# A change to a kernel

A Trainium2 kernel in raw Bass. Each change is traced through the code before it is run; then its result is given, and at the end why.

## The inputs

The reference program's inputs, by name, type and shape:

~~~text
L0_attn_a_x: float32 [2, 1024, 128]
L0_attn_a_w_attn: float32 [128, 384]
L0_attn_a_w_proj: float32 [128, 128]
L0_attn_a_lambda_q1: float32 [4]
L0_attn_a_lambda_q2: float32 [4]
L0_attn_a_lambda_k1: float32 [4]
L0_attn_a_lambda_k2: float32 [4]
L0_attn_a_gamma: float32 [8]
L0_attn_b_Wq: float32 [128, 1024]
L0_attn_b_bq: float32 [1024]
L0_attn_b_Wk: float32 [128, 1024]
L0_attn_b_bk: float32 [1024]
L0_attn_b_Wv: float32 [128, 1024]
L0_attn_b_bv: float32 [1024]
L0_attn_b_Wo: float32 [1024, 128]
L0_attn_b_bo: float32 [128]
L0_ffn_W: float32 [128, 128]
L0_ffn_Wp: float32 [32, 128]
L0_ffn_bp: float32 [32]
L0_ffn_sim: float32 [32, 4]
L0_ffn_temp: float32 [1]
L0_ffn_Wd0: float32 [1, 128]
L0_ffn_Wu0: float32 [128, 1]
L0_ffn_Wd1: float32 [2, 128]
L0_ffn_Wu1: float32 [128, 2]
L0_ffn_Wd2: float32 [4, 128]
L0_ffn_Wu2: float32 [128, 4]
L0_ffn_Wd3: float32 [8, 128]
L0_ffn_Wu3: float32 [128, 8]
~~~

## The kernel

This version passes the check below. Parts that the changes do not touch are left out, as marked.

~~~python
from contextlib import ExitStack
import concourse.bass as bass
from concourse import mybir
F32 = mybir.dt.float32
BF16 = mybir.dt.bfloat16
ALU = mybir.AluOpType
ACT = mybir.ActivationFunctionType
X = mybir.AxisListType.X
P = 128
D = 128
BATCH = 2
T = 1024
NT = T // P
TILES = BATCH * NT
EPS = 1e-5
NEG = -1e30
BIG = 3e38
LAMBDA_INIT = 0.2
A_HD = 4
A_V = 8
GROUPS = 8
TERM_Q = (0, 0, 1, 0, 1, 2)
TERM_K = (0, 1, 0, 2, 1, 0)
M_ROW = len(TERM_Q) * A_HD
H = 16
C = 64
HID = H * C
JB = 4
CHUNKS = C // JB
POOL_HEADS = 5
P_RING = 4
EV_RING = 2
NORM_AT = 3
QKV_AT = (5, 6, 8)
TAKE_AT = (6, 7, 9)
MAX_AT = (8, 10, 11)
PROJ = 32
E = 4
R_PAD = 8
CLAMP_MAX = 4.605170185988092
FT = 4
class Count:
    def __init__(self, sem, per, first=0):
        self.sem, self.per, self.first, self.n = sem, per, first, 0
    def at(self, it, k):
        return it * self.per + (self.first + k)
    def next(self, it):
        self.n += 1
        return self.at(it, self.n)
    def check(self):
        assert self.n == self.per, (self.sem, self.n, self.per)
def phase_a1(nc, x_all, w, ident, rows_q, rows_k, v_nat, pw):
    S = TILES // FT
    with ExitStack() as ctx:
        sb = lambda n, s, d=F32: ctx.enter_context(nc.sbuf_tensor("a1_" + n, s, d))
        sem = lambda n, per: Count(ctx.enter_context(nc.semaphore("a1_" + n)), per)
        xn = sb("xn", [P, FT, D])
        sq = sb("sq", [P, FT, D])
        st = sb("st", [P, 4, FT])
        xnT = sb("xnT", [P, FT * P])
        res = sb("res", [P, FT * P])
        ps_t = ctx.enter_context(nc.psum_tensor("a1_ps_t", [P, FT * P], F32))
        ps = ctx.enter_context(nc.psum_tensor("a1_ps", [P, 3, FT * P], F32))
        dve_step = sem("dve_step", 19)
        rstd_ready = sem("rstd_ready", 1)
        xnT_psum = sem("xnT_psum", 1)
        xnT_ready = sem("xnT_ready", 1)
        qkv_psum = sem("qkv_psum", 3)
        block = ctx.enter_context(nc.Block())
        @block.vector
        def _(dve):
            with dve.Fori(0, S) as s:
                layernorm(nc, dve, dve_step, x_all[:, bass.ds(s * FT, FT), :], xn, sq, st, rstd_ready, s)
                for i, rows in enumerate((rows_q, rows_k)):
                    dve.wait_ge(qkv_psum.sem, qkv_psum.at(s, i + 1))
                    nc.vector.tensor_scalar(res[:], ps[:, i, :], 1.0 / A_HD if i == 0 else 1.0, None, ALU.mult).then_inc(dve_step.sem, 1)
                    dve.wait_ge(dve_step.sem, dve_step.next(s))
                    for part in range(3):
                        dst = rows[:, part, bass.ds(s * FT * P, FT * P)]
                        nc.vector.tensor_copy(dst, res[:]).then_inc(dve_step.sem, 1)
                        dve.wait_ge(dve_step.sem, dve_step.next(s))
                        if part < 2:
                            nc.vector.tensor_tensor(res[:], res[:], dst, ALU.subtract).then_inc(dve_step.sem, 1)
                            dve.wait_ge(dve_step.sem, dve_step.next(s))
                dve.wait_ge(qkv_psum.sem, qkv_psum.at(s, 3))
                nc.vector.tensor_copy(v_nat[:, bass.ds(s * FT, FT), :], ps[:, 2, :].rearrange("p (n d) -> p n d", n=FT)).then_inc(dve_step.sem, 1)
                dve.wait_ge(dve_step.sem, dve_step.next(s))
            dve_step.check()
        @block.gpsimd
        def _(pool):
            with pool.Fori(0, S) as s:
                pool.wait_ge(dve_step.sem, dve_step.at(s, 5))
                nc.gpsimd.tensor_tensor(st[:, 3, :], st[:, 2, :], pw[:, 0:FT], ALU.pow).then_inc(rstd_ready.sem, 1)
        @block.scalar
        def _(act):
            with act.Fori(0, S) as s:
                act.wait_ge(xnT_psum.sem, xnT_psum.at(s, 1))
                nc.scalar.copy(xnT[:], ps_t[:]).then_inc(xnT_ready.sem, 1)
        @block.tensor
        def _(pe):
            with pe.Fori(0, S) as s:
                pe.wait_ge(dve_step.sem, dve_step.at(s, 6))
                for n in range(FT):
                    last = nc.tensor.transpose(ps_t[:, n * P:(n + 1) * P], xn[:, n, :], ident[:])
                last.then_inc(xnT_psum.sem, 1)
                pe.wait_ge(xnT_ready.sem, xnT_ready.at(s, 1))
                for i in range(2):
                    nc.tensor.matmul(ps[:, i, :], w[:, i * D:(i + 1) * D], xnT[:], start=True, stop=True).then_inc(qkv_psum.sem, 1)
                for n in range(FT):
                    last = nc.tensor.matmul(ps[:, 2, n * P:(n + 1) * P], xnT[:, n * P:(n + 1) * P], w[:, 2 * D:3 * D],
                                            start=True, stop=True)
                last.then_inc(qkv_psum.sem, 1)
def layernorm(nc, dve, dve_step, x, xn, sq, st, rstd_ready, s):
    n = xn.shape[1]
    bc = lambda i: st[:, i, :].unsqueeze(2).broadcast_to([P, n, D])
    nc.vector.tensor_reduce(st[:, 0, :], x, X, ALU.add).then_inc(dve_step.sem, 1)
    dve.wait_ge(dve_step.sem, dve_step.next(s))
    nc.vector.scalar_tensor_tensor(xn[:], bc(0), -1.0 / D, x, ALU.mult, ALU.add).then_inc(dve_step.sem, 1)
    dve.wait_ge(dve_step.sem, dve_step.next(s))
    nc.vector.tensor_tensor(sq[:], xn[:], xn[:], ALU.mult).then_inc(dve_step.sem, 1)
    dve.wait_ge(dve_step.sem, dve_step.next(s))
    nc.vector.tensor_reduce(st[:, 1, :], sq[:], X, ALU.add).then_inc(dve_step.sem, 1)
    dve.wait_ge(dve_step.sem, dve_step.next(s))
    nc.vector.tensor_scalar(st[:, 2, :], st[:, 1, :], 1.0 / D, EPS, ALU.mult, ALU.add).then_inc(dve_step.sem, 1)
    dve.wait_ge(dve_step.sem, dve_step.next(s))
    dve.wait_ge(rstd_ready.sem, rstd_ready.at(s, 1))
    nc.vector.tensor_tensor(xn[:], xn[:], bc(3), ALU.mult).then_inc(dve_step.sem, 1)
    dve.wait_ge(dve_step.sem, dve_step.next(s))
def phase_a2(nc, rows_q, rows_k, v_nat, att, k):
    with ExitStack() as ctx:
        sb = lambda n, s, d=F32: ctx.enter_context(nc.sbuf_tensor("a2_" + n, s, d))
        sem = lambda n, per, first=0: Count(ctx.enter_context(nc.semaphore("a2_" + n)), per, first)
# ... lines 133 to 141 left out
        ps = ctx.enter_context(nc.psum_tensor("a2_ps", [P, 8, 512], F32))
# ... lines 143 to 146 left out
        units = [(t, (0, 1, 2, 3)) for t in range(4)] + [(t, hh) for t in range(4, NT) for hh in ((0, 1), (2, 3))]
        sc_psum = sem("sc_psum", len(units))
        max_done = sem("max_done", len(units))
        steps = [(sbk, hh) for sbk in range(NT) for hh in range(4)]
        st_psum = sem("st_psum", len(steps))
        exp_done = sem("exp_done", len(steps))
        av_done = sem("av_done", len(steps), 1)
        o_copied = sem("o_copied", 1)
        oT_psum = sem("oT_psum", 1)
        v1_ready = sem("v1_ready", 1)
        block = ctx.enter_context(nc.Block())
        def base(u):
            return 4 * (u % 2)
        @block.gpsimd
        def _(pool):
            nc.gpsimd.memset(mrows[:], 0.0).then_inc(ready.sem, 1)
            nc.gpsimd.memset(v1[:, :, :, A_V + 1:], 0.0)
            nc.gpsimd.memset(v1[:, :, :, 0:A_V], 0.0)
            nc.gpsimd.memset(v1[:, :, :, A_V:A_V + 1], 1.0).then_inc(ready.sem, 1)
        @block.tensor
        def _(pe):
            pe.wait_ge(ready.sem, 2)
            pe.sem_inc(av_done.sem, 1)
            with pe.Fori(0, BATCH) as b, pe.Fori(0, GROUPS) as g:
                it = b * GROUPS + g
                def spread(sel, rows, bank, stop):
                    for half in range(2):
                        for part in range(3):
                            last = nc.tensor.matmul(ps[:, bank + half, :], sel[:, part, bass.ds(g * P, P)],
                                                    rows[:, part, bass.ds(b * T + half * 512, 512)],
                                                    start=part == 0, stop=stop and part == 2)
                    return last
                pe.wait_ge(dve_step.sem, dve_step.at(it, 0))
                spread(k["sel_q"], rows_q, 0, True).then_inc(rows_psum.sem, 1)
                spread(k["sel_k"], rows_k, 2, True).then_inc(rows_psum.sem, 1)
                pe.wait_ge(rows_sb.sem, rows_sb.at(it, 2))
                for u, (t, heads) in enumerate(units):
                    if u >= 2:
                        pe.wait_ge(max_done.sem, max_done.at(it, u - 1))
                    n = (t + 1) * P
                    for i, hh in enumerate(heads):
                        r = slice(32 * hh, 32 * hh + 32)
                        bank = base(u) + i * (4 // len(heads))
                        for c in range(0, n, 512):
                            w = min(512, n - c)
                            nc.tensor.matmul(ps[:, bank + c // 512, 0:w], rq[r, t * P:(t + 1) * P], rk[r, c:c + w],
                                             start=True, stop=c + w < n)
                        c = t * P
                        last = nc.tensor.matmul(ps[:, bank + c // 512, c % 512:c % 512 + P], k["ident_b"][:], k["mask"][:],
                                                start=False, stop=True)
                    last.then_inc(sc_psum.sem, 1)
                pe.wait_ge(dve_step.sem, dve_step.at(it, 5))
# ... lines 199 to 205 left out
                LAG = 3
                def values(n):
                    sbk, hh = steps[n]
                    pe.wait_ge(exp_done.sem, exp_done.at(it, n + 1))
                    t0 = sbk * P
                    for lo, hi in ((0, 512), (512, T)):
                        lo = max(lo, t0)
                        if lo < hi:
                            last = nc.tensor.matmul(ps[32 * hh:32 * hh + 32, 6 + lo // 512, lo % 512:(hi - 1) % 512 + 1],
                                                    v1[:, sbk, hh // 2, :], ex[:, n % 4, lo - t0:hi - t0],
                                                    start=sbk == 0, stop=sbk == (3 if hi == 512 else NT - 1))
                    last.then_inc(av_done.sem, 1)
                for n, (sbk, hh) in enumerate(steps):
                    if n >= 3:
                        pe.wait_ge(exp_done.sem, exp_done.at(it, n - 2))
# ... lines 221 to 223 left out
                    for c in range(0, width, 512):
                        w = min(512, width - c)
                        last = nc.tensor.matmul(ps[:, bank + c // 512, 0:w], rk[r, sbk * P:(sbk + 1) * P],
                                                rq[r, sbk * P + c:sbk * P + c + w], start=True, stop=c > 0)
                        if c == 0:
                            last = nc.tensor.matmul(ps[:, bank, 0:P], k["ident_b"][:], k["mask_t"][:], start=False, stop=True)
                    last.then_inc(st_psum.sem, 1)
                    if n >= LAG:
                        values(n - LAG)
                for n in range(len(steps) - LAG, len(steps)):
                    values(n)
                pe.wait_ge(o_copied.sem, o_copied.at(it, 1))
# ... lines 236 to 239 left out
        def _(act):
            with act.Fori(0, BATCH) as b, act.Fori(0, GROUPS) as g:
                it = b * GROUPS + g
                flat = lambda lo: ps[:, lo:lo + 2, :].rearrange("p a b -> p (a b)")
                act.wait_ge(rows_psum.sem, rows_psum.at(it, 1))
                nc.scalar.copy(rq[:], flat(0)).then_inc(rows_sb.sem, 1)
                act.wait_ge(rows_psum.sem, rows_psum.at(it, 2))
                nc.scalar.activation(rk[:], flat(2), ACT.Identity, bias=k["one_rows"][:]).then_inc(rows_sb.sem, 1)
                act.wait_ge(rows_psum.sem, rows_psum.at(it, 3))
                nc.scalar.copy(rq[:], flat(0)).then_inc(rows_sb.sem, 1)
                for n, (sbk, hh) in enumerate(steps):
                    act.wait_ge(st_psum.sem, st_psum.at(it, n + 1))
                    if n >= 4:
                        act.wait_ge(av_done.sem, av_done.at(it, n - 3))
                    width = T - sbk * P
                    nc.scalar.activation(ex[:, n % 4, 0:width], flat(2 * (n % 3))[:, 0:width], ACT.Exp).then_inc(exp_done.sem, 1)
                act.wait_ge(av_done.sem, av_done.at(it, len(steps)))
                nc.scalar.copy(o_sb[:], flat(6)).then_inc(o_copied.sem, 1)
        @block.vector
        def _(dve):
            dve.wait_ge(ready.sem, 2)
            dve.sem_inc(dve_step.sem, 1)
            with dve.Fori(0, BATCH) as b, dve.Fori(0, GROUPS) as g:
                it = b * GROUPS + g
                dve.wait_ge(av_done.sem, av_done.at(it, 0))
                nc.vector.tensor_copy(
                    v1[:, :, :, 0:A_V],
                    v_nat[:, bass.ds(b * NT, NT), bass.ds(g * 2 * A_V, 2 * A_V)].rearrange("p n (v c) -> p n v c", v=2)).then_inc(v1_ready.sem, 1)
                for u, (t, heads) in enumerate(units):
                    dve.wait_ge(sc_psum.sem, sc_psum.at(it, u + 1))
                    n = (t + 1) * P
                    src = ps[:, base(u):base(u) + 4, :].rearrange("p (h a) c -> p h (a c)", h=len(heads))[:, :, 0:n]
                    nc.vector.tensor_reduce(negm[:, t, heads[0]:heads[-1] + 1], src, X, ALU.max, negate=True).then_inc(max_done.sem, 1)
                dve.wait_ge(max_done.sem, max_done.at(it, len(units)))
                for part in range(3):
                    dst = mrows[:].rearrange("p n (h r) -> p n h r", h=4)[:, :, :, M_ROW + part]
                    nc.vector.tensor_copy(dst, negm[:]).then_inc(dve_step.sem, 1)
                    dve.wait_ge(dve_step.sem, dve_step.next(it))
                    if part < 2:
                        nc.vector.tensor_tensor(negm[:], negm[:], dst, ALU.subtract).then_inc(dve_step.sem, 1)
                        dve.wait_ge(dve_step.sem, dve_step.next(it))
                dve.wait_ge(oT_psum.sem, oT_psum.at(it, 1))
                o4 = ps[:, 0:2, :].rearrange("p a (n h c) -> p (a n) h c", n=4, h=4)
                nc.vector.reciprocal(rd[:], o4[:, :, :, A_V]).then_inc(dve_step.sem, 1)
                dve.wait_ge(dve_step.sem, dve_step.next(it))
                sub1 = rd[:].rearrange("p n (v s) -> p n v s", s=2)[:, :, :, 1]
                nc.vector.tensor_scalar(sub1, sub1, k["lam"][:], None, ALU.mult).then_inc(dve_step.sem, 1)
                dve.wait_ge(dve_step.sem, dve_step.next(it))
                for n in range(0, NT, 2):
                    nc.vector.tensor_tensor(oh[:, n:n + 2], o4[:, n:n + 2, :, 0:A_V],
                                            rd[:, n:n + 2].unsqueeze(3).broadcast_to([P, 2, 4, A_V]), ALU.mult).then_inc(dve_step.sem, 1)
                    dve.wait_ge(dve_step.sem, dve_step.next(it))
                oh5 = oh[:].rearrange("p n (v s) c -> p n v s c", s=2)
                dst = att[:, bass.ds(b * NT, NT), bass.ds(g * 2 * A_V, 2 * A_V)].rearrange("p n (v c) -> p n v c", v=2)
                nc.vector.tensor_tensor(dst, oh5[:, :, :, 0, :], oh5[:, :, :, 1, :], ALU.subtract).then_inc(dve_step.sem, 1)
                dve.wait_ge(dve_step.sem, dve_step.next(it))
            dve_step.check()
def phase_a3(nc, x_all, att, w_proj, ident, gamma8, pw):
    S = TILES // FT
    HV = D // A_V
    with ExitStack() as ctx:
        sb = lambda n, s, d=F32: ctx.enter_context(nc.sbuf_tensor("a3_" + n, s, d))
        sem = lambda n, per: Count(ctx.enter_context(nc.semaphore("a3_" + n)), per)
# ... lines 303 to 306 left out
        ps_t = ctx.enter_context(nc.psum_tensor("a3_ps_t", [P, FT * P], F32))
        ps_o = ctx.enter_context(nc.psum_tensor("a3_ps_o", [P, FT, D], F32))
# ... lines 309 to 315 left out
        def _(dve):
            with dve.Fori(0, S) as s:
                a = att[:, bass.ds(s * FT, FT), :].rearrange("p n (h c) -> p (n h) c", c=A_V)
                nc.vector.tensor_tensor(sq[:], a, a, ALU.mult).then_inc(dve_step.sem, 1)
                dve.wait_ge(dve_step.sem, dve_step.next(s))
                nc.vector.tensor_reduce(ms[:, 0, :], sq[:], X, ALU.add).then_inc(dve_step.sem, 1)
                dve.wait_ge(dve_step.sem, dve_step.next(s))
                nc.vector.tensor_scalar(ms[:, 1, :], ms[:, 0, :], 1.0 / A_V, EPS, ALU.mult, ALU.add).then_inc(dve_step.sem, 1)
                dve.wait_ge(dve_step.sem, dve_step.next(s))
                dve.wait_ge(rms_ready.sem, rms_ready.at(s, 1))
                nc.vector.tensor_tensor(nrm[:], a, ms[:, 2, :].unsqueeze(2).broadcast_to([P, FT * HV, A_V]), ALU.mult).then_inc(dve_step.sem, 1)
                dve.wait_ge(dve_step.sem, dve_step.next(s))
                nc.vector.tensor_tensor(nrm[:], nrm[:], gamma8[:].unsqueeze(1).broadcast_to([P, FT * HV, A_V]), ALU.mult).then_inc(dve_step.sem, 1)
                dve.wait_ge(dve_step.sem, dve_step.next(s))
                dve.wait_ge(o_psum.sem, o_psum.at(s, 1))
                xs = x_all[:, bass.ds(s * FT, FT), :]
                nc.vector.tensor_tensor(xs, ps_o[:], xs, ALU.add).then_inc(dve_step.sem, 1)
                dve.wait_ge(dve_step.sem, dve_step.next(s))
            dve_step.check()
        @block.gpsimd
        def _(pool):
            with pool.Fori(0, S) as s:
                pool.wait_ge(dve_step.sem, dve_step.at(s, 3))
                nc.gpsimd.tensor_tensor(ms[:, 2, :], ms[:, 1, :], pw[:, 0:FT * HV], ALU.pow).then_inc(rms_ready.sem, 1)
        @block.scalar
        def _(act):
            with act.Fori(0, S) as s:
                act.wait_ge(nT_psum.sem, nT_psum.at(s, 1))
                nc.scalar.copy(nT[:], ps_t[:]).then_inc(nT_ready.sem, 1)
        @block.tensor
        def _(pe):
            with pe.Fori(0, S) as s:
                pe.wait_ge(dve_step.sem, dve_step.at(s, 5))
                for n in range(FT):
                    last = nc.tensor.transpose(ps_t[:, n * P:(n + 1) * P],
                                               nrm[:, n * HV:(n + 1) * HV, :].rearrange("p h c -> p (h c)"), ident[:])
                last.then_inc(nT_psum.sem, 1)
                pe.wait_ge(nT_ready.sem, nT_ready.at(s, 1))
                for n in range(FT):
                    last = nc.tensor.matmul(ps_o[:, n, :], nT[:, n * P:(n + 1) * P], w_proj[:], start=True, stop=True)
                last.then_inc(o_psum.sem, 1)
def phase_f(nc, tag, x_all, k, out_dram):
    S = TILES // FT
    with ExitStack() as ctx:
        sb = lambda n, s, d=F32: ctx.enter_context(nc.sbuf_tensor(f"{tag}_{n}", s, d))
        sem = lambda n, per: Count(ctx.enter_context(nc.semaphore(f"{tag}_{n}")), per)
# ... lines 362 to 371 left out
        psum = lambda n, s: ctx.enter_context(nc.psum_tensor(f"{tag}_{n}", s, F32))
# ... lines 373 to 388 left out
        stored = ctx.enter_context(nc.semaphore(f"{tag}_stored"))
        block = ctx.enter_context(nc.Block())
        @block.vector
        def _(dve):
            with dve.Fori(0, S) as s:
# ... lines 394 to 397 left out
                dve.wait_ge(p_psum.sem, p_psum.at(s, 1))
                nc.vector.tensor_scalar(pr[:, 0, :], ps_p[:], k["bp"][:], None, ALU.add).then_inc(dve_step.sem, 1)
                dve.wait_ge(dve_step.sem, dve_step.next(s))
                nc.vector.tensor_tensor(pr[:, 1, :], pr[:, 0, :], pr[:, 0, :], ALU.mult).then_inc(dve_step.sem, 1)
# ... lines 402 to 416 left out
                dve.wait_ge(exp_done.sem, exp_done.at(s, 1))
                nc.vector.tensor_reduce(row(3), g[:, 2], X, ALU.add).then_inc(dve_step.sem, 1)
                dve.wait_ge(dve_step.sem, dve_step.next(s))
                nc.vector.reciprocal(row(4), row(3)).then_inc(dve_step.sem, 1)
# ... lines 421 to 440 left out
                dve.wait_ge(o_psum.sem, o_psum.at(s, 1))
                nc.vector.tensor_tensor(xs, ps_o[:], xs, ALU.add).then_inc(dve_step.sem, 1)
                dve.wait_ge(dve_step.sem, dve_step.next(s))
            dve_step.check()
        @block.gpsimd
        def _(pool):
            with pool.Fori(0, S) as s:
                pool.wait_ge(dve_step.sem, dve_step.at(s, 5))
                nc.gpsimd.tensor_tensor(st[:, 3, :], st[:, 2, :], k["pw"][:, 0:FT], ALU.pow).then_inc(rstd_ready.sem, 1)
                pool.wait_ge(dve_step.sem, dve_step.at(s, 9))
                nc.gpsimd.tensor_tensor(r1[:, 7, :], lg[:, :, E], k["ph"][:, 0:FT], ALU.pow).then_inc(rstd_ready.sem, 1)
        @block.scalar
        def _(act):
            with act.Fori(0, S) as s:
                act.wait_ge(xnT_psum.sem, xnT_psum.at(s, 1))
                nc.scalar.copy(xnT[:], ps_t[:]).then_inc(xnT_ready.sem, 1)
                act.wait_ge(dve_step.sem, dve_step.at(s, 14))
                nc.scalar.activation(g[:, 2], g[:, 1], ACT.Exp).then_inc(exp_done.sem, 1)
                act.wait_ge(dT_psum.sem, dT_psum.at(s, 1))
                nc.scalar.copy(downT[:], ps_dT[:]).then_inc(dT_ready.sem, 1)
        @block.tensor
        def _(pe):
            with pe.Fori(0, S) as s:
                tile = lambda n: slice(n * P, (n + 1) * P)
                pe.wait_ge(dve_step.sem, dve_step.at(s, 6))
                for n in range(FT):
                    last = nc.tensor.transpose(ps_t[:, tile(n)], xn[:, n, :], k["ident"][:])
                last.then_inc(xnT_psum.sem, 1)
                pe.wait_ge(xnT_ready.sem, xnT_ready.at(s, 1))
                nc.tensor.matmul(ps_p[:], k["wpT"][:], xnT[:], start=True, stop=True).then_inc(p_psum.sem, 1)
                for n in range(FT):
                    nc.tensor.matmul(ps_d[:, n, :], xnT[:, tile(n)], k["wdT"][:], start=True, stop=True)
                pe.wait_ge(dve_step.sem, dve_step.at(s, 8))
                for n in range(FT):
                    nc.tensor.matmul(ps_l[:, n, 0:E], pr[:, 0, tile(n)], k["simn"][:], start=True, stop=True)
                    last = nc.tensor.matmul(ps_l[:, n, E:E + 1], pr[:, 1, tile(n)], k["ones32"][:, 0:1], start=True, stop=True)
                last.then_inc(l_psum.sem, 1)
                pe.wait_ge(dve_step.sem, dve_step.at(s, 24))
                for n in range(FT):
                    last = nc.tensor.transpose(ps_dT[:, tile(n)], down[:, n].rearrange("p e r -> p (e r)"), k["ident"][:])
                last.then_inc(dT_psum.sem, 1)
                pe.wait_ge(dT_ready.sem, dT_ready.at(s, 1))
                for n in range(FT):
                    nc.tensor.matmul(ps_o[:, n, :], xnT[:, tile(n)], k["wT"][:], start=True, stop=False)
                    last = nc.tensor.matmul(ps_o[:, n, :], downT[:, tile(n)], k["wu"][:], start=False, stop=True)
                last.then_inc(o_psum.sem, 1)
        if out_dram is not None:
            @block.sync
            def _(sp):
                for s in range(S):
                    sp.wait_ge(dve_step.sem, (s + 1) * dve_step.per)
                    sp.dma_start(out_dram[:, s * FT:(s + 1) * FT, :], x_all[:, s * FT:(s + 1) * FT, :]).then_inc(stored, 16)
                sp.wait_ge(stored, 16 * S)
def phase_b(nc, x_all, k):
    with ExitStack() as ctx:
        sb = lambda n, s, d=F32: ctx.enter_context(nc.sbuf_tensor("b_" + n, s, d))
        sem = lambda n, per: Count(ctx.enter_context(nc.semaphore("b_" + n)), per)
        xn = sb("xn", [P, 1, D])
        sq = sb("sq", [P, 1, D])
        st = sb("st", [P, 4, 1])
        xnT = sb("xnT", [P, P])
        q = sb("q", [P, 2, H, C])
        key = sb("key", [P, 2, H, C])
        val = sb("val", [P, 2, H, C])
        m = sb("m", [P, 2, H, C])
        kmin = sb("kmin", [P, H, C])
        o = sb("o", [P, H, C])
        osum = sb("osum", [P, 1, D])
        p_ring = sb("p_ring", [P, P_RING, H * JB * C])
        ev_ring = sb("ev_ring", [P, EV_RING, H * JB * C])
        oT = sb("oT", [P, HID])
        acc = ctx.enter_context(nc.psum_tensor("b_acc", [P, 4, H, C // 2], F32))
        stage = ctx.enter_context(nc.psum_tensor("b_stage", [P, 4, 512], F32))
        xn_step = sem("xn_step", 6)
        m_step = sem("m_step", 5)
        o_step = sem("o_step", 4)
        x_step = sem("x_step", 2)
        rstd_ready = sem("rstd_ready", 1)
        xnT_psum = sem("xnT_psum", 1)
        xnT_ready = sem("xnT_ready", 1)
        qkv_psum = sem("qkv_psum", 3)
        qkv_taken = sem("qkv_taken", 3)
        product = sem("product", 2 * CHUNKS)
        shifted = sem("shifted", CHUNKS)
        exp_done = sem("exp_done", CHUNKS)
        ev_dve = sem("ev_dve", CHUNKS)
        ev_pool = sem("ev_pool", CHUNKS)
        paired = sem("paired", 2 * CHUNKS)
        summed = sem("summed", CHUNKS)
        oT_psum = sem("oT_psum", 1)
        oT_ready = sem("oT_ready", 1)
        o_psum = sem("o_psum", 1)
        block = ctx.enter_context(nc.Block())
        DH = H - POOL_HEADS
        def all_tiles(eng, tile):
            tile(0, 0, True, False)
            with eng.Fori(0, (TILES - 2) // 2) as u:
                tile(2 * u + 1, 1, False, False)
                tile(2 * u + 2, 0, False, False)
            tile(TILES - 1, 1, False, True)
        def chunk(ring, c):
            n = C - JB * c
            return ring[:, c % ring.shape[1], 0:H * JB * n].rearrange("p (h j i) -> p h j i", h=H, j=JB)
        def keys(t, buf, c, h=slice(0, H)):
            n = C - JB * c
            return t[:, buf, h, JB * c:JB * c + JB].unsqueeze(3).broadcast_to([P, t[:, buf, h].shape[1], JB, n])
        def queries(t, buf, c):
            n = C - JB * c
            return t[:, buf, :, JB * c:C].unsqueeze(2).broadcast_to([P, H, JB, n])
        def flat(t, buf):
            return t[:, buf].rearrange("p h c -> p (h c)")
        def ahead_of(it, buf, last, c, lag):
            if c + lag < CHUNKS:
                return it, buf, c + lag
            return None if last else (it + 1, 1 - buf, c + lag - CHUNKS)
        @block.vector
        def _(dve):
            def multiply(it, buf, c, first):
                if c >= P_RING or not first:
                    dve.wait_ge(summed.sem, summed.at(it, c - P_RING + 1))
                pc = chunk(p_ring, c)
                nc.vector.tensor_tensor(pc, queries(q, buf, c), keys(key, buf, c), ALU.mult).then_inc(product.sem, 1)
                dve.wait_ge(product.sem, product.at(it, 2 * c + 1))
                corner = pc[:, :, :, 0:JB]
                nc.vector.tensor_tensor(corner, corner, k["corner"][:].unsqueeze(1).broadcast_to([P, H, JB, JB]),
                                        ALU.min).then_inc(product.sem, 1)
            def norm(it):
                xn_step.n = 0
                layernorm(nc, dve, xn_step, x_all[:, bass.ds(it, 1), :], xn, sq, st, rstd_ready, it)
            def take(it, buf, i):
                dst, bias = ((q, "bq8"), (key, "bk"), (val, "bv"))[i]
                dve.wait_ge(qkv_psum.sem, qkv_psum.at(it, i + 1))
                src = stage[:, 2 * (i % 2):2 * (i % 2) + 2, :].rearrange("p a b -> p (a b)")
                nc.vector.scalar_tensor_tensor(flat(dst, buf), src, 0.125 if i == 0 else 1.0, k[bias][:],
                                               ALU.mult, ALU.add).then_inc(qkv_taken.sem, 1)
            def maxima(it, buf, part):
                if part == 0:
                    dve.wait_ge(qkv_taken.sem, qkv_taken.at(it, 2))
                    nc.vector.tensor_tensor_scan(flat(m, buf), k["reset_max"][:], flat(key, buf), 0.0,
                                                 ALU.min, ALU.max).then_inc(m_step.sem, 1)
                elif part == 1:
                    nc.vector.tensor_tensor_scan(kmin[:].rearrange("p h c -> p (h c)"), k["reset_min"][:], flat(key, buf), 0.0,
                                                 ALU.max, ALU.min).then_inc(m_step.sem, 1)
                else:
                    dve.wait_ge(m_step.sem, m_step.at(it, 2))
                    nc.vector.tensor_tensor(m[:, buf], m[:, buf], q[:, buf], ALU.mult).then_inc(m_step.sem, 1)
                    nc.vector.tensor_tensor(kmin[:], kmin[:], q[:, buf], ALU.mult).then_inc(m_step.sem, 1)
                    dve.wait_ge(m_step.sem, m_step.at(it, 4))
                    nc.vector.tensor_tensor(m[:, buf], m[:, buf], kmin[:], ALU.max).then_inc(m_step.sem, 1)
                    dve.wait_ge(m_step.sem, m_step.at(it, 5))
            def divide(it):
                dve.wait_ge(summed.sem, summed.at(it, CHUNKS))
                halves = [slice(0, C // 2), slice(C // 2, C)]
                for half in range(2):
                    nc.vector.reciprocal(kmin[:, :, halves[half]], acc[:, 2 + half]).then_inc(o_step.sem, 1)
                dve.wait_ge(o_step.sem, o_step.at(it, 2))
                for half in range(2):
                    nc.vector.tensor_tensor(o[:, :, halves[half]], acc[:, half], kmin[:, :, halves[half]],
                                            ALU.mult).then_inc(o_step.sem, 1)
            def residual(it):
                dve.wait_ge(o_psum.sem, o_psum.at(it, 1))
                nc.vector.tensor_tensor(osum[:, 0, :], stage[:, 2, 0:D], k["bo"][:], ALU.add).then_inc(x_step.sem, 1)
                dve.wait_ge(x_step.sem, x_step.at(it, 1))
                xs = x_all[:, bass.ds(it, 1), :]
                nc.vector.tensor_tensor(xs, xs, osum[:], ALU.add).then_inc(x_step.sem, 1)
            def tile(it, buf, first, last):
                for c in range(CHUNKS):
                    coming = ahead_of(it, buf, last, c, 2)
                    if coming:
                        multiply(*coming, first and c + 2 < CHUNKS)
                    pc, ev = chunk(p_ring, c), chunk(ev_ring, c)
                    dve.wait_ge(exp_done.sem, exp_done.at(it, c + 1))
                    if c >= EV_RING or not first:
                        dve.wait_ge(summed.sem, summed.at(it, c - EV_RING + 1))
                    nc.vector.tensor_tensor(ev[:, 0:DH], pc[:, 0:DH], keys(val, buf, c, slice(0, DH)),
                                            ALU.mult).then_inc(ev_dve.sem, 1)
                    dve.wait_ge(ev_dve.sem, ev_dve.at(it, c + 1))
                    dve.wait_ge(ev_pool.sem, ev_pool.at(it, c + 1))
                    nc.vector.tensor_tensor(pc[:, :, 0:2], pc[:, :, 0:2], pc[:, :, 2:4], ALU.add).then_inc(paired.sem, 1)
                    nc.vector.tensor_tensor(ev[:, :, 0:2], ev[:, :, 0:2], ev[:, :, 2:4], ALU.add).then_inc(paired.sem, 1)
                    if not first and c == 2:
                        residual(it - 1)
                    if last:
                        continue
                    if c == NORM_AT:
                        norm(it + 1)
                    if c in TAKE_AT:
                        take(it + 1, 1 - buf, TAKE_AT.index(c))
                    if c in MAX_AT:
                        maxima(it + 1, 1 - buf, MAX_AT.index(c))
                divide(it)
            norm(0)
            for i in range(3):
                take(0, 0, i)
            for part in range(3):
                maxima(0, 0, part)
            multiply(0, 0, 0, True)
            multiply(0, 0, 1, True)
            all_tiles(dve, tile)
            residual(TILES - 1)
        @block.gpsimd
        def _(pool):
            def root(it):
                pool.wait_ge(xn_step.sem, xn_step.at(it, 5))
                nc.gpsimd.tensor_tensor(st[:, 3, :], st[:, 2, :], k["pw"][:, 0:1], ALU.pow).then_inc(rstd_ready.sem, 1)
            def shift(it, buf, c):
                pool.wait_ge(product.sem, product.at(it, 2 * c + 2))
                pc = chunk(p_ring, c)
                nc.gpsimd.tensor_tensor(pc, pc, queries(m, buf, c), ALU.subtract).then_inc(shifted.sem, 1)
            def tile(it, buf, first, last):
                for c in range(CHUNKS):
                    coming = ahead_of(it, buf, last, c, 1)
                    if coming:
                        shift(*coming)
                    pool.wait_ge(exp_done.sem, exp_done.at(it, c + 1))
                    if c >= EV_RING or not first:
                        pool.wait_ge(summed.sem, summed.at(it, c - EV_RING + 1))
                    pc, ev = chunk(p_ring, c), chunk(ev_ring, c)
                    nc.gpsimd.tensor_tensor(ev[:, DH:H], pc[:, DH:H], keys(val, buf, c, slice(DH, H)),
                                            ALU.mult).then_inc(ev_pool.sem, 1)
                    if not last and c == NORM_AT:
                        root(it + 1)
            root(0)
            shift(0, 0, 0)
            all_tiles(pool, tile)
        @block.scalar
        def _(act):
            def copy_xnT(it):
                act.wait_ge(xnT_psum.sem, xnT_psum.at(it, 1))
                nc.scalar.copy(xnT[:], stage[:, 0, 0:P]).then_inc(xnT_ready.sem, 1)
            def copy_oT(it):
                act.wait_ge(oT_psum.sem, oT_psum.at(it, 1))
                nc.scalar.copy(oT[:], stage[:, 0:2, :].rearrange("p a b -> p (a b)")).then_inc(oT_ready.sem, 1)
            def tile(it, buf, first, last):
                for c in range(CHUNKS):
                    act.wait_ge(shifted.sem, shifted.at(it, c + 1))
                    pc = p_ring[:, c % P_RING, 0:H * JB * (C - JB * c)]
                    nc.scalar.activation(pc, pc, ACT.Exp).then_inc(exp_done.sem, 1)
                    if not first and c == 1:
                        copy_oT(it - 1)
                    if not last and c == NORM_AT + 1:
                        copy_xnT(it + 1)
            copy_xnT(0)
            all_tiles(act, tile)
            copy_oT(TILES - 1)
        @block.tensor
        def _(pe):
            def turn_xn(it):
                pe.wait_ge(xn_step.sem, xn_step.at(it, 6))
                nc.tensor.transpose(stage[:, 0, 0:P], xn[:, 0, :], k["ident"][:]).then_inc(xnT_psum.sem, 1)
            def qkv(it, i):
                pe.wait_ge(xnT_ready.sem, xnT_ready.at(it, 1))
                if i == 2:
                    pe.wait_ge(qkv_taken.sem, qkv_taken.at(it, 1))
                for half in range(2):
                    last = nc.tensor.matmul(stage[:, 2 * (i % 2) + half, :], xnT[:],
                                            k["wqkv"][:, i, half * 512:(half + 1) * 512], start=True, stop=True)
                last.then_inc(qkv_psum.sem, 1)
            def turn_o(it):
                pe.wait_ge(o_step.sem, o_step.at(it, 4))
                of = o[:].rearrange("p h c -> p (h c)")
                for i in range(HID // P):
                    last = nc.tensor.transpose(stage[:, i // 4, i % 4 * P:(i % 4 + 1) * P], of[:, i * P:(i + 1) * P],
                                               k["ident"][:])
                last.then_inc(oT_psum.sem, 1)
            def project(it):
                pe.wait_ge(oT_ready.sem, oT_ready.at(it, 1))
                for i in range(HID // P):
                    last = nc.tensor.matmul(stage[:, 2, 0:D], oT[:, i * P:(i + 1) * P], k["wo"][:, i, :],
                                            start=i == 0, stop=i == HID // P - 1)
                last.then_inc(o_psum.sem, 1)
            def tile(it, buf, first, last_tile):
                for c in range(CHUNKS):
                    if c == 0 and not first:
                        pe.wait_ge(o_step.sem, o_step.at(it - 1, 4))
                    pe.wait_ge(paired.sem, paired.at(it, 2 * c + 2))
                    j0, n = JB * c, C - JB * c
                    for w, ring in enumerate((ev_ring, p_ring)):
                        src = chunk(ring, c)
                        for half in range(2):
                            lo, hi = max(j0, half * 32), half * 32 + 32
                            if lo >= hi:
                                continue
                            for j in range(2):
                                last = nc.tensor.matmul(acc[:, 2 * w + half, :, lo - 32 * half:], k["ident"][:],
                                                        src[:, :, j, lo - j0:hi - j0],
                                                        start=c == 0 and j == 0, stop=hi - j0 <= JB and j == 1)
                    last.then_inc(summed.sem, 1)
                    if not first and c == 0:
                        turn_o(it - 1)
                    if not first and c == 1:
                        project(it - 1)
                    if last_tile:
                        continue
                    if c == NORM_AT + 1:
                        turn_xn(it + 1)
                    if c in QKV_AT:
                        qkv(it + 1, QKV_AT.index(c))
            turn_xn(0)
            for i in range(3):
                qkv(0, i)
            all_tiles(pe, tile)
            turn_o(TILES - 1)
            project(TILES - 1)
def build(nc, a, out):
    with ExitStack() as ctx, ExitStack() as ctx_a:
        sb = lambda n, s, d=F32: ctx.enter_context(nc.sbuf_tensor(n, s, d))
        sb_a = lambda n, s, d=F32: ctx_a.enter_context(nc.sbuf_tensor(n, s, d))
        x_all = sb("x_all", [P, TILES, D])
        k = {}
        for name, shape, dt in (
            ("ident", [P, P], F32), ("wT", [P, D], F32), ("wpT", [P, PROJ], F32), ("wdT", [P, E * R_PAD], F32),
            ("wu", [E * R_PAD, D], F32), ("bp", [PROJ, 1], F32), ("sim", [PROJ, E], F32), ("temp", [PROJ, 1], F32),
            ("rank4", [P, E], F32), ("wqkv", [P, 3, HID], F32), ("bq8", [P, HID], F32), ("bk", [P, HID], F32),
            ("bv", [P, HID], F32), ("bo", [P, D], F32), ("wo", [P, HID // P, D], F32), ("corner", [P, JB, JB], F32),
            ("reset_max", [P, HID], F32), ("reset_min", [P, HID], F32),
        ):
            k[name] = sb("k_" + name, shape, dt)
        loads = list(k)
        for name, shape in (("pw", [P, 64]), ("ph", [P, 64]), ("ones32", [PROJ, PROJ]), ("simn", [PROJ, E]), ("lam", [P, 1]),
                            ("gamma8", [P, A_V]), ("tmp", [P, 4, A_HD])):
            k[name] = sb("k_" + name, shape)
        t32 = sb("t32", [PROJ, 6, E])
        for name, shape, dt in (
            ("w_attn", [P, 3 * D], F32), ("w_proj", [P, D], F32), ("ident_b", [P, P], BF16), ("mask", [P, P], BF16),
            ("mask_t", [P, P], BF16), ("sel_q", [P, 3, GROUPS * P], BF16), ("sel_k", [P, 3, GROUPS * P], BF16),
            ("one_rows", [P, 1], F32), ("lams", [P, 4, A_HD], F32), ("gamma", [P, A_V], F32),
        ):
            k[name] = sb_a("k_" + name, shape, dt)
            loads.append(name)
        loaded = ctx.enter_context(nc.semaphore("loaded"))
        filled = ctx.enter_context(nc.semaphore("filled"))
        dve_step = Count(ctx.enter_context(nc.semaphore("k_dve_step")), 0)
        act_step = Count(ctx.enter_context(nc.semaphore("k_act_step")), 0)
        pool_step = Count(ctx.enter_context(nc.semaphore("k_pool_step")), 0)
        norm_psum = ctx.enter_context(nc.semaphore("norm_psum"))
        with ExitStack() as ctx2:
            ps = ctx2.enter_context(nc.psum_tensor("k_ps", [PROJ, E], F32))
            block = ctx2.enter_context(nc.Block())
            n_loads = 16 * (len(loads) + 1)
            @block.sync
            def _(sp):
                sp.dma_start(x_all[:], a["x"]).then_inc(loaded, 16)
                for name in loads[0::2]:
                    sp.dma_start(k[name][:], a[name]).then_inc(loaded, 16)
            @block.scalar
            def _(act):
                for name in loads[1::2]:
                    act.dma_start(k[name][:], a[name]).then_inc(loaded, 16)
                act.wait_ge(dve_step.sem, dve_step.at(0, 2))
                nc.scalar.activation(k["lams"][:, 0, 0:2], k["lams"][:, 2, 0:2], ACT.Exp).then_inc(act_step.sem, 1)
                act.wait_ge(dve_step.sem, dve_step.at(0, 3))
                nc.scalar.activation(t32[:, 4, 1:2], t32[:, 4, 0:1], ACT.Exp).then_inc(act_step.sem, 1)
            @block.gpsimd
            def _(pool):
                nc.gpsimd.memset(k["pw"][:], -0.5).then_inc(filled, 1)
                nc.gpsimd.memset(k["ph"][:], 0.5).then_inc(filled, 1)
                nc.gpsimd.memset(k["ones32"][:], 1.0).then_inc(filled, 1)
                pool.wait_ge(filled, 3)
                pool.wait_ge(dve_step.sem, dve_step.at(0, 5))
                nc.gpsimd.tensor_tensor(t32[:, 2, :], t32[:, 1, :], k["ph"][0:PROJ, 0:E], ALU.pow).then_inc(pool_step.sem, 1)
            @block.tensor
            def _(pe):
                pe.wait_ge(filled, 3)
                pe.wait_ge(dve_step.sem, dve_step.at(0, 4))
                nc.tensor.matmul(ps[:], k["ones32"][:], t32[:, 0, :], start=True, stop=True).then_inc(norm_psum, 1)
            @block.vector
            def _(dve):
                dve.wait_ge(loaded, n_loads)
                lams = k["lams"]
                nc.vector.tensor_tensor(k["tmp"][:, 0:2, :], lams[:, 0:4:2, :], lams[:, 1:4:2, :], ALU.mult).then_inc(dve_step.sem, 1)
                dve.wait_ge(dve_step.sem, dve_step.next(0))
                nc.vector.tensor_reduce(lams[:, 2, 0:2], k["tmp"][:, 0:2, :], X, ALU.add).then_inc(dve_step.sem, 1)
                dve.wait_ge(dve_step.sem, dve_step.next(0))
                nc.vector.tensor_scalar(t32[:, 4, 0:1], k["temp"][:], CLAMP_MAX, None, ALU.min).then_inc(dve_step.sem, 1)
                dve.wait_ge(dve_step.sem, dve_step.next(0))
                nc.vector.tensor_tensor(t32[:, 0, :], k["sim"][:], k["sim"][:], ALU.mult).then_inc(dve_step.sem, 1)
                dve.wait_ge(dve_step.sem, dve_step.next(0))
                dve.wait_ge(norm_psum, 1)
                nc.vector.tensor_copy(t32[:, 1, :], ps[:]).then_inc(dve_step.sem, 1)
                dve.wait_ge(dve_step.sem, dve_step.next(0))
                dve.wait_ge(pool_step.sem, pool_step.at(0, 1))
                nc.vector.tensor_scalar(t32[:, 3, :], t32[:, 2, :], 1e-12, None, ALU.max).then_inc(dve_step.sem, 1)
                dve.wait_ge(dve_step.sem, dve_step.next(0))
                nc.vector.reciprocal(t32[:, 5, :], t32[:, 3, :]).then_inc(dve_step.sem, 1)
                dve.wait_ge(dve_step.sem, dve_step.next(0))
                nc.vector.tensor_tensor(t32[:, 0, :], k["sim"][:], t32[:, 5, :], ALU.mult).then_inc(dve_step.sem, 1)
                dve.wait_ge(dve_step.sem, dve_step.next(0))
                dve.wait_ge(act_step.sem, act_step.at(0, 2))
                nc.vector.tensor_scalar(k["simn"][:], t32[:, 0, :], t32[:, 4, 1:2], None, ALU.mult).then_inc(dve_step.sem, 1)
                dve.wait_ge(dve_step.sem, dve_step.next(0))
                nc.vector.tensor_tensor(k["tmp"][:, 3, 0:1], lams[:, 0, 0:1], lams[:, 0, 1:2], ALU.subtract).then_inc(dve_step.sem, 1)
                dve.wait_ge(dve_step.sem, dve_step.next(0))
                nc.vector.tensor_scalar(k["lam"][:], k["tmp"][:, 3, 0:1], LAMBDA_INIT, None, ALU.add).then_inc(dve_step.sem, 1)
                dve.wait_ge(dve_step.sem, dve_step.next(0))
                nc.vector.tensor_scalar(k["bq8"][:], k["bq8"][:], 0.125, None, ALU.mult).then_inc(dve_step.sem, 1)
                dve.wait_ge(dve_step.sem, dve_step.next(0))
                nc.vector.tensor_scalar(k["gamma8"][:], k["gamma"][:], 1.0 - LAMBDA_INIT, None, ALU.mult).then_inc(dve_step.sem, 1)
                dve.wait_ge(dve_step.sem, dve_step.next(0))
# ... lines 840 to 850 left out
def kernel(**inputs):
# ... lines 852 to 856 left out
    A, B, F = "L0_attn_a_", "L0_attn_b_", "L0_ffn_"
# ... lines 858 to 883 left out
    for name, terms in (("sel_q", TERM_Q), ("sel_k", TERM_K)):
        sel = np.zeros((P, 3, GROUPS, 4, 32), np.float32)
        for g in range(GROUPS):
            for h in range(4):
                for t, part in enumerate(terms):
                    for d in range(A_HD):
                        sel[(4 * g + h) * A_HD + d, part, g, h, t * A_HD + d] = 1.0
# ... lines 891 to 894 left out
    arrays["rank4"] = rows(np.arange(E, 0, -1).astype(np.float32))
    corner = np.full((JB, JB), BIG, np.float32)
    for j in range(JB):
        corner[j, :j] = -1e38
    arrays["corner"] = rows(corner)
    first = (np.arange(HID) % C == 0)
    arrays["reset_max"] = rows(np.where(first, -BIG, BIG).astype(np.float32))
    arrays["reset_min"] = rows(np.where(first, BIG, -BIG).astype(np.float32))
    nc = bacc.Bacc("TRN2", target_bir_lowering=False, num_devices=1)
    feeds, args = {}, {}
    for name, v in arrays.items():
        v = np.ascontiguousarray(v)
        feeds[f"in_{name}"] = v
        args[name] = nc.dram_tensor(f"in_{name}", v.shape, mybir.dt.from_np(v.dtype), kind="ExternalInput").ap()
    args["x"] = args["x"].rearrange("b (n p) d -> p (b n) d", p=P)
    out = nc.dram_tensor("out", x.shape, F32, kind="ExternalOutput").ap()
# ... lines 911 to 914 left out
~~~

## The check

Each version is built for the chip and then run in the instruction-level simulator with its race detector on. The run must end, and the outputs must be finite and agree with the reference within bounds. A version can fail by a data race, a semaphore race, a deadlock, NaN or inf, wrong values, a read of memory that it has not written, or a refusal by the build. The simulator fills memory that was never written with NaN and refuses most reads of bytes that still belong to an earlier tile.

## Change 1, to the kernel above

~~~diff
--- before.py
+++ after.py
@@ -25,15 +25,20 @@
 H = 16
 C = 64
 HID = H * C
-JB = 4
+JB = 2
 CHUNKS = C // JB
 POOL_HEADS = 5
-P_RING = 4
-EV_RING = 2
-NORM_AT = 3
-QKV_AT = (5, 6, 8)
-TAKE_AT = (6, 7, 9)
-MAX_AT = (8, 10, 11)
+P_RING = 8
+EV_RING = 4
+MULTIPLY_AHEAD = 5
+SHIFT_AHEAD = 3
+FOLD_EV = tuple(range(CHUNKS))
+FOLD_P = tuple(range(24, CHUNKS))
+NORM_AT = 5
+QKV_AT = (8, 9, 11)
+TAKE_AT = (9, 10, 12)
+MAX_AT = (13, 14, 15)
+PROJECT_AT = 3
 PROJ = 32
 E = 4
 R_PAD = 8
@@ -525,7 +530,7 @@
         exp_done = sem("exp_done", CHUNKS)
         ev_dve = sem("ev_dve", CHUNKS)
         ev_pool = sem("ev_pool", CHUNKS)
-        paired = sem("paired", 2 * CHUNKS)
+        folded = sem("folded", len(FOLD_EV) + len(FOLD_P))
         summed = sem("summed", CHUNKS)
         oT_psum = sem("oT_psum", 1)
         oT_ready = sem("oT_ready", 1)
@@ -564,6 +569,14 @@
                 corner = pc[:, :, :, 0:JB]
                 nc.vector.tensor_tensor(corner, corner, k["corner"][:].unsqueeze(1).broadcast_to([P, H, JB, JB]),
                                         ALU.min).then_inc(product.sem, 1)
+            def fold(it, c):
+                if c in FOLD_EV or c in FOLD_P:
+                    dve.wait_ge(ev_dve.sem, ev_dve.at(it, c + 1))
+                    dve.wait_ge(ev_pool.sem, ev_pool.at(it, c + 1))
+                for ring, which in ((ev_ring, FOLD_EV), (p_ring, FOLD_P)):
+                    if c in which:
+                        t = chunk(ring, c)
+                        nc.vector.tensor_tensor(t[:, :, 0], t[:, :, 0], t[:, :, 1], ALU.add).then_inc(folded.sem, 1)
             def norm(it):
                 xn_step.n = 0
                 layernorm(nc, dve, xn_step, x_all[:, bass.ds(it, 1), :], xn, sq, st, rstd_ready, it)
@@ -605,20 +618,18 @@
                 nc.vector.tensor_tensor(xs, xs, osum[:], ALU.add).then_inc(x_step.sem, 1)
             def tile(it, buf, first, last):
                 for c in range(CHUNKS):
-                    coming = ahead_of(it, buf, last, c, 2)
+                    coming = ahead_of(it, buf, last, c, MULTIPLY_AHEAD)
                     if coming:
-                        multiply(*coming, first and c + 2 < CHUNKS)
+                        multiply(*coming, first and c + MULTIPLY_AHEAD < CHUNKS)
                     pc, ev = chunk(p_ring, c), chunk(ev_ring, c)
                     dve.wait_ge(exp_done.sem, exp_done.at(it, c + 1))
                     if c >= EV_RING or not first:
                         dve.wait_ge(summed.sem, summed.at(it, c - EV_RING + 1))
                     nc.vector.tensor_tensor(ev[:, 0:DH], pc[:, 0:DH], keys(val, buf, c, slice(0, DH)),
                                             ALU.mult).then_inc(ev_dve.sem, 1)
-                    dve.wait_ge(ev_dve.sem, ev_dve.at(it, c + 1))
-                    dve.wait_ge(ev_pool.sem, ev_pool.at(it, c + 1))
-                    nc.vector.tensor_tensor(pc[:, :, 0:2], pc[:, :, 0:2], pc[:, :, 2:4], ALU.add).then_inc(paired.sem, 1)
-                    nc.vector.tensor_tensor(ev[:, :, 0:2], ev[:, :, 0:2], ev[:, :, 2:4], ALU.add).then_inc(paired.sem, 1)
-                    if not first and c == 2:
+                    if c > 0:
+                        fold(it, c - 1)
+                    if not first and c == PROJECT_AT + 1:
                         residual(it - 1)
                     if last:
                         continue
@@ -628,14 +639,15 @@
                         take(it + 1, 1 - buf, TAKE_AT.index(c))
                     if c in MAX_AT:
                         maxima(it + 1, 1 - buf, MAX_AT.index(c))
+                fold(it, CHUNKS - 1)
                 divide(it)
             norm(0)
             for i in range(3):
                 take(0, 0, i)
             for part in range(3):
                 maxima(0, 0, part)
-            multiply(0, 0, 0, True)
-            multiply(0, 0, 1, True)
+            for c in range(MULTIPLY_AHEAD):
+                multiply(0, 0, c, True)
             all_tiles(dve, tile)
             residual(TILES - 1)
         @block.gpsimd
@@ -649,7 +661,7 @@
                 nc.gpsimd.tensor_tensor(pc, pc, queries(m, buf, c), ALU.subtract).then_inc(shifted.sem, 1)
             def tile(it, buf, first, last):
                 for c in range(CHUNKS):
-                    coming = ahead_of(it, buf, last, c, 1)
+                    coming = ahead_of(it, buf, last, c, SHIFT_AHEAD)
                     if coming:
                         shift(*coming)
                     pool.wait_ge(exp_done.sem, exp_done.at(it, c + 1))
@@ -661,7 +673,8 @@
                     if not last and c == NORM_AT:
                         root(it + 1)
             root(0)
-            shift(0, 0, 0)
+            for c in range(SHIFT_AHEAD):
+                shift(0, 0, c)
             all_tiles(pool, tile)
         @block.scalar
         def _(act):
@@ -676,7 +689,7 @@
                     act.wait_ge(shifted.sem, shifted.at(it, c + 1))
                     pc = p_ring[:, c % P_RING, 0:H * JB * (C - JB * c)]
                     nc.scalar.activation(pc, pc, ACT.Exp).then_inc(exp_done.sem, 1)
-                    if not first and c == 1:
+                    if not first and c == PROJECT_AT:
                         copy_oT(it - 1)
                     if not last and c == NORM_AT + 1:
                         copy_xnT(it + 1)
@@ -713,22 +726,26 @@
                 for c in range(CHUNKS):
                     if c == 0 and not first:
                         pe.wait_ge(o_step.sem, o_step.at(it - 1, 4))
-                    pe.wait_ge(paired.sem, paired.at(it, 2 * c + 2))
+                    pe.wait_ge(ev_dve.sem, ev_dve.at(it, c + 1))
+                    pe.wait_ge(ev_pool.sem, ev_pool.at(it, c + 1))
+                    if c in FOLD_EV or c in FOLD_P:
+                        pe.wait_ge(folded.sem, folded.at(it, sum(f <= c for f in FOLD_EV + FOLD_P)))
                     j0, n = JB * c, C - JB * c
-                    for w, ring in enumerate((ev_ring, p_ring)):
+                    for w, (ring, which) in enumerate(((ev_ring, FOLD_EV), (p_ring, FOLD_P))):
                         src = chunk(ring, c)
+                        last_j = 0 if c in which else JB - 1
                         for half in range(2):
                             lo, hi = max(j0, half * 32), half * 32 + 32
                             if lo >= hi:
                                 continue
-                            for j in range(2):
+                            for j in range(last_j + 1):
                                 last = nc.tensor.matmul(acc[:, 2 * w + half, :, lo - 32 * half:], k["ident"][:],
                                                         src[:, :, j, lo - j0:hi - j0],
-                                                        start=c == 0 and j == 0, stop=hi - j0 <= JB and j == 1)
+                                                        start=c == 0 and j == 0, stop=hi - j0 <= JB and j == last_j)
                     last.then_inc(summed.sem, 1)
-                    if not first and c == 0:
+                    if not first and c == PROJECT_AT - 1:
                         turn_o(it - 1)
-                    if not first and c == 1:
+                    if not first and c == PROJECT_AT:
                         project(it - 1)
                     if last_tile:
                         continue
~~~

### Trace

1. The diff, hunk by hunk.
   - Constants: `JB` 4→2, so `CHUNKS` 16→32. `P_RING` becomes 8 and `EV_RING` 4. New lags are `MULTIPLY_AHEAD = 5` and `SHIFT_AHEAD = 3`. `FOLD_EV` covers chunks 0..31 and `FOLD_P` 24..31. `NORM_AT` becomes 5, with new `QKV_AT`, `TAKE_AT`, `MAX_AT` and `PROJECT_AT = 3`.
   - Semaphores: `paired` becomes `folded`, 32+8 = 40 per tile.
   - New vector `fold(it, c)`: one add per ring, on `ev_ring` and `p_ring`.
   - Vector `tile`: lag 5; the two pair adds and their `ev_dve`/`ev_pool` waits go; `fold(it, c - 1)` is added; `residual` moves to c = 4; `fold(it, 31)` precedes `divide`.
   - Vector prologue: five `multiply` calls.
   - Pool: shift lag 3, and three shifts in the prologue.
   - Scalar: `copy_oT` moves to c = 3; `copy_xnT` stays at `NORM_AT + 1`, now 6.
   - Tensor: waits on `ev_dve`, `ev_pool` and `folded`; `last_j` is added; `turn_o` moves to c = 2 and `project` to c = 3; `turn_xn` stays at `NORM_AT + 1`.

2. Space. `p_ring` was 4 × 16·4·64·4 B = 64 KiB per partition and is now 8 × 16·2·64·4 B = 64 KiB. `ev_ring` is 32 KiB in both versions. `k["corner"]` shrinks from 64 to 16 bytes. The semaphore count is unchanged. Nothing grows.

3. Corner and matmul ranges. The host builds `corner` from `JB`, so its 2×2 array has `corner[1, 0] = -1e38`, and `pc[:, :, :, 0:JB]` is [P,16,2,2]. The c = 0 matmuls with `start` write 16·32 = 512 columns into each `acc` bank, so both halves of both sums are initialised in full. Half 0 ends at c = 15, where 32−30 = 2 ≤ `JB`, and half 1 at c = 31. At c = 24..31 only j = 0 of the folded `p_ring` is read. Shapes and flags hold.

4. `p_ring` slots. Does `multiply(c)` overwrite slot c % 8 too early? It waits for `summed.at(it, c - 7)`, meaning chunk c−8 is summed. For c = 8 that is value 1, chunk 0. For chunk 0 of the next tile it is 32·(it+1) − 7, the previous tile's chunk 24. Tile 0's chunks 0..7 use fresh slots. The tensor queue attaches `summed` to its last matmul after waiting for `ev_dve` and `ev_pool` of the chunk, so both multipliers' reads are covered as well. This closes.

5. `ev_ring` and folding. Chunk c waits for `summed.at(it, c - 3)`, that is chunk c−4, the earlier user of slot c % 4. `fold` waits for both `ev_dve` and `ev_pool` at c+1 before changing `t[:, :, 0]`, so the Pool's reads of `pc` and writes of `ev` are complete. The tensor count is 1 at c = 0, 24 at c = 23, 26 at c = 24 and 40 at c = 31, matching the order ev then p inside `fold`. The operands are fp32 SBUF views of [P,16,n] on the vector engine, with output equal to the first input; chunk 31 has n = 2. The data order is sound.

6. Lags against back pressure. Vector iteration c issues `multiply(c+5)`, needing chunk c−3 summed; `fold(c-3)` ran in iteration c−2. Pool iteration c shifts c+3, whose product came in vector iteration c−2. At c = 31 `multiply(it+1, 4)` needs chunk 28 summed, and `fold(28)` ran in iteration 29. These lags alone make no cycle.

7. The delayed fold changes when the tensor engine can finish a chunk: chunk c's matmuls need `fold(c)`, which, for any c but a tile's last, runs in vector iteration c+1 after `dve.wait_ge(exp_done.sem, exp_done.at(it, c + 1))` with that later c. So the matmuls of chunk c, for any c but a tile's last, now need the exponential of chunk c+1. Every tensor helper placed after chunk c's matmuls inherits this.

8. `turn_o` and `copy_oT`. The tensor engine reaches `turn_o(it-1)` after chunk 2, needing `fold(2)` in vector iteration 3, hence `exp_done` 4. The scalar loop at c = 3 issues that exponential first and only then calls `copy_oT`. `project` after chunk 3 needs `fold(3)`, in vector iteration 4, hence `exp_done` 5; `copy_oT` is already able to finish by then. `residual` at vector c = 4 follows `fold(3)` in the same iteration. This path closes.

9. `turn_xn` and `copy_xnT`, tile 0, at c = 6. Does the same delay leave room here? On the scalar queue, c = 6 waits for `shifted` 7, issues the exponential giving `exp_done` 7, then runs `copy_xnT(1)`, whose first line is `act.wait_ge(xnT_psum.sem, xnT_psum.at(it, 1))`: value 2. The prologue's `turn_xn(0)` supplied 1.
   - The second increment is `turn_xn(1)`, which the tensor engine issues only after chunk 6's matmuls.
   - Those wait for `folded.at(0, 7)`, as chunks 0..6 are all in `FOLD_EV`.
   - The seventh `folded` increment is `fold(0, 6)`, in vector iteration 7.
   - Before it, iteration 7 waits for `exp_done.at(0, 8)`.
   - The eighth exponential is scalar c = 7, behind `copy_xnT(1)` in the same program.
   
   The ring is closed: scalar on tensor, tensor on vector, vector on scalar.

10. Can another line break the ring? `norm(1)` at vector c = 5 completes: `root(1)` runs after Pool chunk 5, which needs `exp_done` 6 and `summed` 2, both available, so `xn_step` is not the obstacle. `folded` is incremented nowhere but in `fold`, `xnT_psum` only in `turn_xn`, and `exp_done` only in the scalar loop. The Trainium skill says engines have their own instruction streams and meet only through semaphores, and that the scalar queue is strict FIFO; the wait precedes chunk 7's exponential in that stream. In the old code the pair adds of chunk 4 ran in vector iteration 4, needing only `exp_done` 5, issued before `copy_xnT`. No schedule avoids the new cycle.

11. The remaining helpers. `qkv(1, 0)` after tensor chunk 8 needs `fold(8)` in vector iteration 9, before `take` in that iteration; the pairs 9/10 and 11/12 fit likewise. `maxima` at 13..15 precedes the next tile's first product, issued at c = 27. Nothing fails earlier in tile 0 on the printed lines. Lines of `build` and `kernel` left out do not touch these semaphores as far as is shown.

12. Forecast. The buffer reuse, counts and sums hold. The certain fault is the three-engine wait cycle in tile 0: `copy_xnT(1)` waits on `turn_xn(1)`, behind chunk 6's fold, behind chunk 7's exponential, behind `copy_xnT(1)`. The version should stop there, before any output of phase B is complete.

Verdict before the run: it deadlocks (chance of passing: 3 in 100).

### Result

The version deadlocked.

~~~text
DeadlockException: Deadlock detected!
simulate(): machine quiescent with 43 timeline(s) still parked — deadlock:
  core 0 I-1685: parked on SemWait { wait: SyncWait { sync_type: semaphore, id: 150, ant_name: Some("b_exp_done"), wait_mode: sem_ge_imm, wait_value: Some(8), wait_reg: None }, receive_overhead_ns: 11 }
  core 0 I-3477: parked on SemWait { wait: SyncWait { sync_type: semaphore, id: 150, ant_name: Some("b_exp_done"), wait_mode: sem_ge_imm, wait_value: Some(8), wait_reg: None }, receive_overhead_ns: 8 }
  core 0 I-4397: parked on SemWait { wait: SyncWait { sync_type: semaphore, id: 144, ant_name: Some("b_xnT_psum"), wait_mode: sem_ge_imm, wait_value: Some(2), wait_reg: None }, receive_overhead_ns: 8 }
[cut]
~~~

## Trying a fix

Step 9 found it: `b_exp_done` parked at 8 is the vector wait before `fold(0, 6)`, and `b_xnT_psum` parked at 2 is `copy_xnT(1)`. The message is cut there. This repair issues chunk 7's exponential first: the copy moves one scalar iteration later.

~~~diff
--- before.py
+++ after.py
@@ -692,5 +692,5 @@
                     if not first and c == PROJECT_AT:
                         copy_oT(it - 1)
-                    if not last and c == NORM_AT + 1:
+                    if not last and c == NORM_AT + 2:
                         copy_xnT(it + 1)
             copy_xnT(0)
~~~

Scalar c = 7 now gives `exp_done` 8 before the copy, so `fold(6)`, chunk 6's matmuls and `turn_xn` can finish. `qkv` first needs `xnT_ready` after chunk 8, and `take` at 9 follows `fold(8)`. No count or space changes. A later fault hidden by the stop, in the tile handover or the values, remains the risk; the printed orders there hold, so a pass is likely. Chance of passing: 90 in 100.

The patched version passed the check.

The run confirms that the wait ring is gone and that the check's later parts pass with it; the patched version was not run on a chip. The patch cures the fault: the program's order changes, no wait is loosened, and `copy_xnT` only lets one more exponential go first. No line of the change is given up. Two of the printed instructions are parked on `exp_done` 8; only the vector and Pool loops wait on that semaphore, each for 8 in its iteration 7, so the wait that the try names is one and Pool's is the other.

## Why change 1 failed

The deciding rule is in the code: each engine runs its program in order, and a helper placed after chunk c's matmuls, for any c but a tile's last, now needs chunk c+1's exponential. Before the change, the pair adds ran in the chunk's own vector iteration, which protected the copy. A chip would hang too: every wait is a real semaphore wait, and the Trainium skill's overview has engines meet only through semaphores.

The trace in hindsight. Step 9 decided it. Step 10 rightly ruled out `norm(1)` as the obstacle, since, of the exponentials and sums, `root(1)` needs only `exp_done` 6 and, through `multiply(0, 10)` ahead of `norm(1)`, `summed` 3. The failing run reached tile 0's ring and not the points of step 8 or the helpers after chunk 6 in step 11; the patched version ran both with those positions unchanged and passed. Steps 4 and 5 on ring reuse and folding are supported by it too, as it keeps those lines. The trace named no second fault, and the runs showed none.

To carry over. When a producer step is moved later in its engine's program, recheck every helper that waits on the consumer's queue: list which later increments it now needs and whether any of them, directly or through other engines, comes only after the waiting engine's own wait.
